# A change to a kernel

A Trainium2 kernel in raw Bass for eight cores. Each change is traced through the code before it is run; then its result is given, and at the end why.

## The inputs

From the reference program:

~~~python
kernel_name = 'mk_recurrent_d1_jaxref_1024_4e6351'
~~~

The reference program's inputs, by name, type and shape, before any split over the cores:

~~~text
L0_attn_x: float32 [2, 8192, 1024]
L0_attn_Wq: float32 [1024, 1024]
L0_attn_bq: float32 [1024]
L0_attn_Wk: float32 [1024, 1024]
L0_attn_bk: float32 [1024]
L0_attn_Wv: float32 [1024, 1024]
L0_attn_bv: float32 [1024]
L0_attn_Wo: float32 [1024, 1024]
L0_attn_bo: float32 [1024]
L0_ffn_W_fc: float32 [4096, 1024]
L0_ffn_ln_w: float32 [4096]
L0_ffn_ln_b: float32 [4096]
L0_ffn_W_proj: float32 [1024, 4096]
~~~

## The kernel

This version passes the check below. Parts that the changes do not touch are left out, as marked.

~~~python
import numpy as np
from contextlib import ExitStack
import ml_dtypes
import concourse.bass as bass
import concourse.mybir as mybir
F32 = mybir.dt.float32
BF16 = mybir.dt.bfloat16
AF = mybir.ActivationFunctionType
ALU = mybir.AluOpType
AXX = mybir.AxisListType.X
D = 1024
HP = 8
FF = 4096
HCN = FF // 128
SEQ = 8192
NG = SEQ // 512
# ... lines 17 to 19 left out
def build():
    nc = bass.Bass("TRN2", target_bir_lowering=False)
    def inp(name, shape, dt=F32):
        return nc.dram_tensor(name, shape, dt, kind="ExternalInput").ap()
    x_kv = inp("x_kv", [SEQ, D])
    Wq_p = inp("Wq_p", [D, D])
    Wk_p = inp("Wk_p", [D, D])
    Wv = inp("Wv", [D, D])
    Wo = inp("Wo", [D, D])
    bq_c = inp("bq_c", [128, 8])
    bk_c = inp("bk_c", [128, 8])
    bv_c = inp("bv_c", [128, 8])
# ... lines 32 to 34 left out
    lnw_i = inp("lnw", [128, HCN])
    lnb_i = inp("lnb", [128, HCN])
    tabk = inp("tabk", [NG, 128, 4096], BF16)
    tabq = inp("tabq", [4, 128, 4096], BF16)
    ind_i = inp("ind", [128, 1024], BF16)
    mask_i = inp("mask", [128, 512], BF16)
    y = nc.dram_tensor("y", [OWN, D], F32, kind="ExternalOutput").ap()
    K_dram = nc.dram_tensor("K_dram", [HP, 128, SEQ], BF16).ap()
    V_dram = nc.dram_tensor("V_dram", [HP, 128, 64 * 192], BF16).ap()
# ... lines 44 to 49 left out
    S = nc.alloc_semaphore
# ... lines 51 to 54 left out
    masks = sb("masks", [128, 512], BF16)
    bqc = sb("bqc", [128, 8])
    bkc = sb("bkc", [128, 8])
    bvc = sb("bvc", [128, 8])
    lnwc = sb("lnwc", [128, HCN])
    lnbc = sb("lnbc", [128, HCN])
    uacc = sb("uacc", [16, 4])
    udiag = sb("udiag", [16, 16])
    bias8 = sb("bias8", [128, 8])
    gsum = sb("gsum", [128, 64])
    gs2 = sb("gs2", [128, 2])
    thr = sb("thr", [128, 4])
    Q_sb = sb("Q_sb", [128, HP * OWN], BF16)
    psS = [es.enter_context(nc.psum_tensor(f"psS{i}", [128, 1024], F32)) for i in range(2)]
    pb = [es.enter_context(nc.psum_tensor(f"pb{i}", [128, 512], F32)) for i in range(4)]
# ... lines 70 to 91 stand in the diff
    rst = [sbA(f"rst{i}", [128, 4]) for i in range(2)]
    esA.close()
    esW = ExitStack()
    acc1 = esW.enter_context(nc.sbuf_tensor("acc1", [128, D], F32))
    acc0 = esW.enter_context(nc.sbuf_tensor("acc0", [128, D], F32))
    zb = [esW.enter_context(nc.sbuf_tensor(f"zb{i}", [128, D], F32)) for i in range(3)]
    wo_sb = esW.enter_context(nc.sbuf_tensor("wo_sb", [128, 8 * D], BF16))
    esB = ExitStack()
    sbB = lambda name, shape, dt=F32: esB.enter_context(nc.sbuf_tensor(name, shape, dt))
    xn5 = sbB("xn5", [128, 4 * 4096], BF16)
    wfc = [sbB(f"wfc{i}", [128, D], BF16) for i in range(3)]
    zst = [sbB(f"zst{i}", [128, 512]) for i in range(4)]
    wfb = [sbB(f"wfb{i}", [128, D]) for i in range(3)]
# ... lines 105 to 118 left out
    t1 = [sbD(f"t1{i}", [128, 512]) for i in range(2)]
    hsq = [sbD(f"hsq{i}", [128, D], BF16) for i in range(2)]
    hs = sbD("hs", [128, D])
    hs1 = sbD("hs1", [128, 256])
    hq1 = sbD("hq1", [128, 512])
    xf = [sbD(f"xf{i}", [128, D]) for i in range(2)]
    out = [sbD(f"out{i}", [128, D]) for i in range(2)]
    meanc = sbD("meanc", [128, 16])
    negmu = sbD("negmu", [128, 16])
    varc = sbD("varc", [128, 16])
    rstdc = sbD("rstdc", [128, 16])
    bob = sbD("bob", [128, D])
    esD.close()
# ... lines 132 to 137 stand in the diff
    q_x = [S(f"q_x{i}") for i in range(4)]
    s_bst = S("bn_stats_done")
    s_mv = S("mean_var_done")
    s_lnv = S("ln_of_var")
    s_rst = S("rstd_done")
    s_xn = S("x_normed")
    s_tr = S("x_transposed")
    s_xev = S("xnT_copied")
    s_xo = S("own_xnT_kept")
    q_xn = S("q_xn")
    q_tab = [S("q_tab0"), S("q_tab1")]
    s_k = S("qk_projected")
    s_kev = S("qk_copied")
    s_m = S("rope_products")
    s_rope = S("rotated")
    s_sq = S("squared")
    s_ind = S("norms_summed")
    s_uk = S("k_norms_maxed")
    s_uq = S("q_norms_maxed")
    q_ko = [S("q_ko0"), S("q_ko1")]
    s_v = S("v_projected")
    s_vev = S("v_copied")
    q_vo = [S("q_vo0"), S("q_vo1")]
    q_g = [S("q_g0"), S("q_g1")]
    s_gabs = S("gabs_summed")
    s_gd = S("gamma_dve")
    s_gp = S("gamma_pe")
    s_bd = S("bound_dve")
# ... lines 166 to 206 left out
    KU = lambda g, p: 4 * g + 4 * (g // 4) + p
    QU = lambda s, p: 20 * s + 16 + p
    NU = 80
    NST = [16 * s + 10 for s in range(4)]
    UNITS = [(q, s) for q in range(8) for s in range(4)]
    G0 = [0]
    for q, s in UNITS:
        G0.append(G0[-1] + NST[s])
    NSTEP = G0[-1]
# ... lines 216 to 227 left out
    for G in range(NSTEP):
        u, k = STEPS[G][0], G - G0[STEPS[G][0]]
        at = G + 2 if u == 0 else max(G + 2, G0[u] + 4 + k // 2)
        AV1[at].append(G)
        AV2[at + 1].append(G)
    NB = 4 * HCN
# ... lines 234 to 236 left out
    for G in range(NSTEP):
        k, n = G - G0[STEPS[G][0]], FILL[-1]
        if G < hold or k < 2 or 4 <= k < 7 or len(STEPS[G][3]) == 2:
            more = 0
        elif k < 4:
            more = 2 * k - 2
        else:
            more = 2 if n % 16 < 8 or n % 8 in (0, 3, 6) else 1
        more = min(more, 8 - n % 8, 8 * (NB + 1) - n)
        FILL.append(n + more)
        if more and (n + more) % 8 == 0:
# ... lines 248 to 254 left out
    for u in range(31):
        at = max(at, G0[u + 1] + 2)
# ... lines 257 to 261 left out
    for G in range(NSTEP):
# ... lines 263 to 276 left out
        PREP[G] = todo.pop(0)
        if not todo:
            ends.append(G)
    assert len(ORDER) == 64 and not todo
    TILE_AT = [ORDER.index(j) for j in range(64)]
    FREE_AT = {G0[4 * q + 3] + min(16 * r + 15, NST[3] - 1): (q + 1, r) for q in range(7) for r in range(4)}
    tr_ps = [psS[0][:, 0:512].bitcast(BF16), psS[0][:, 512:1024].bitcast(BF16)]
    kA, kB = psS[1][:, 0:512], psS[1][:, 512:1024]
    v0, v1 = pb[0], pb[1]
    ku, qu = pb[2], pb[3]
    cA, cB = pb[0], pb[1]
    fps = [pb[2], pb[3]]
# ... lines 289 to 294 stand in the diff
        e.wait_ge(s_xo, NG)
        e.wait_ge(s_gabs, 64)
        e.wait_ge(s_uk, 2 * NG)
        e.wait_ge(s_bd, 4)
        e.wait_ge(s_gd, 3)
        e.wait_ge(q_ko[0], 16 * 32)
        e.wait_ge(q_ko[1], 16 * 32)
        e.wait_ge(q_vo[0], 16 * 8)
        e.wait_ge(q_vo[1], 16 * 8)
        e.wait_ge(q_xn, 16 * 4)
    def attn_over(e):
        e.wait_ge(s_pv, NSTEP)
# ... lines 307 to 316 left out
    def sync_program(e):
        def load_x(g, sub):
            if g:
                e.wait_ge(s_xn, 4 * (g - 1) + sub + 1)
            r0 = 512 * g + 128 * sub
            e.dma_start(out=xt[:, sub * D:(sub + 1) * D], in_=x_kv[r0:r0 + 128, :]).then_inc(q_x[sub], 16)
        def load_tab(t):
            s, r = divmod(t, 5)
            if t >= 2:
                e.wait_ge(s_rope, 4 * (t - 1))
            src = tabq[s] if r == 4 else tabk[4 * s + r]
            e.dma_start(out=tab[t % 2][:], in_=src).then_inc(q_tab[t % 2], 16)
        def store_k(g, p):
            n = 4 * g + p
# ... lines 331 to 349 stand in the diff
            if g + 2 < NG:
                load_x(g + 2, 0)
                load_x(g + 2, 1)
            store_k(g, 1)
            if g + 2 < NG:
                load_x(g + 2, 2)
                load_x(g + 2, 3)
            store_k(g, 2)
# ... lines 358 to 376 stand in the diff
            for n in BLOCKS_AT.get(G, []):
                hc, tt = divmod(n, 4)
                e.wait_ge(s_zc, n + 1)
                e.dma_start(out=z_dram[hc, :, tt * 512:(tt + 1) * 512], in_=zst[n % 4][:]).then_inc(q_z[n % 4], 16)
            if G in FREE_AT:
                e.wait_ge(s_pv, G + 1)
                load_kv(*FREE_AT[G])
        ffn1_over(e)
        prep_over(e)
        for i in range(8):
            e.dma_start(out=wpp[:].rearrange("p (c n) -> p c n", c=HCN)[:, 4 * i:4 * i + 4, :],
                        in_=wp_dram.rearrange("c p n -> p c n")[:, 4 * i:4 * i + 4, :]).then_inc(q_w2, 16)
# ... lines 389 to 400 left out
                load_xf(tc + 2)
        e.wait_ge(q_y[0], 16 * 8)
        e.wait_ge(q_y[1], 16 * 8)
    def gpsimd_program(e):
        e.memset(identb[:], 0.0).then_inc(s_const, 1)
        e.wait_ge(s_const, 1)
        e.affine_select(out=identb[:], in_=identb[:], compare_op=ALU.not_equal, fill=1.0, base=0,
                        pattern=[[-1, 128]], channel_multiplier=1)
        e.memset(epscol[:], LN_EPS)
        e.memset(uacc[:], 0.0).then_inc(s_const, 1)
        wv = lambda w: w.rearrange("(c p) n -> p c n", p=128)
        wsv = lambda w: w[:].rearrange("p (c n) -> p c n", c=8)
# ... lines 413 to 421 stand in the diff
            ms = e.memset(Vst[i][:].rearrange("p (c v) -> p c v", v=192)[:, :, 64:128], 1.0)
        ms.then_inc(s_const, 1)
        def load_g(j):
            if j >= 2:
                e.wait_ge(s_gabs, j - 1)
            src = WfT[j] if j < 32 else WpT[j - 32]
            e.dma_start(out=gt[j % 2][:], in_=src).then_inc(q_g[j % 2], 16)
        for g in range(NG):
            s, k = divmod(g, 4)
            e.wait_ge(s_xev, 4 * g + 1)
            if k == 0 and s >= 2:
                e.wait_ge(s_k, QU(s - 2, 3) + 1)
                e.wait_ge(q_xn, 16 * (s - 1))
            e.tensor_copy(out=xo[s % 2][:].rearrange("p (f t) -> p f t", f=8)[:, :, 128 * k:128 * (k + 1)],
                          in_=xnT[g % 2][:].rearrange("p (f t) -> p f t", f=8)[:, :, 0:128]).then_inc(s_xo, 1)
# ... lines 437 to 443 stand in the diff
            j = ORDER[n]
            src = WfT[j] if j < HCN else WpT[j - HCN]
            e.dma_start(out=wfb[n % 3][:], in_=src).then_inc(q_wf[n % 3], 16)
        e.memset(acc1[:], 0.0)
        e.memset(acc0[:], 0.0).then_inc(s_const, 1)
        load_w(0)
        load_w(1)
        load_w(2)
        for n in range(64):
            e.wait_ge(s_tern, n + 1)
            if n + 3 < 64:
                load_w(n + 3)
# ... lines 456 to 473 left out
    def tensor_program(e):
        e.wait_ge(s_const, 2)
        def transpose_x(g, sub):
            w = 4 * g + sub
            e.wait_ge(s_xn, w + 1)
            if w >= 2:
                e.wait_ge(s_xev, w - 1)
            for fc in range(8):
                tr = e.transpose(tr_ps[w % 2][:, fc * 128:(fc + 1) * 128], xnb[w % 2][:, fc * 128:(fc + 1) * 128],
                                 identb[:])
            tr.then_inc(s_tr, 1)
        def project_k(g, p):
            u = KU(g, p)
            if p == 0:
                e.wait_ge(s_xev, 4 * (g + 1))
            if g == 0:
                e.wait_ge(q_wk[p], 16)
            if u:
                e.wait_ge(s_kev, 2 * (u - 1) if p == 0 and g % 4 == 0 else 2 * u)
            for ab, bank in ((0, kA), (1, kB)):
                for fc in range(8):
                    c = fc * D + 256 * p + 128 * ab
                    mm = e.matmul(bank, Wk_sb[:, c:c + 128], xnT[g % 2][:, fc * 512:(fc + 1) * 512],
                                  start=(fc == 0), stop=(fc == 7))
            mm.then_inc(s_k, 1)
        def project_q(s, p):
            u = QU(s, p)
            banks = (kA, kB) if p % 2 == 0 else (v0[:], v1[:])
            if p == 0:
                e.wait_ge(s_xo, 4 * (s + 1))
# ... lines 504 to 510 stand in the diff
                for fc in range(8):
                    c = fc * D + 256 * p + 128 * ab
                    mm = e.matmul(banks[ab], Wq_sb[:, c:c + 128], xo[s % 2][:, fc * 512:(fc + 1) * 512],
                                  start=(fc == 0), stop=(fc == 7))
            mm.then_inc(s_k, 1)
        def project_v(g, sub):
            v = 4 * g + sub
            if v == 0:
                e.wait_ge(q_wv, 16)
            if v:
# ... lines 521 to 526 stand in the diff
                                  Wv_sb[:, fc * D + 512 * half:fc * D + 512 * (half + 1)],
                                  start=(fc == 0), stop=(fc == 7))
            mm.then_inc(s_v, 1)
        def norms(u, p, bank):
            e.wait_ge(s_sq, u + 1)
            e.matmul(bank[:], ind_s[:, 128 * p:128 * (p + 1)], sq[u % 2][:, 0:512], start=(p == 0), stop=False)
            e.matmul(bank[:], ind_s[:, 512 + 128 * p:512 + 128 * (p + 1)], sq[u % 2][:, 512:1024],
# ... lines 534 to 583 stand in the diff
                e.wait_ge(s_ex, G - 1)
            if parts[0][0] == 16 * s:
                e.wait_ge(q_kv[s], 32 * (q + 1))
            b = psS[G % 2]
            qc = q * OWN + s * 512
            for kc, a, o in parts:
                w = 512 - 128 * a
                e.matmul(b[:, o:o + w], Ksb[0:64, 128 * kc:128 * (kc + 1)], Q_sb[0:64, qc + 128 * a:qc + 512],
                         start=True, stop=True)
                mm = e.matmul(b[:, 512 + o:512 + o + w], Ksb[64:128, 128 * kc:128 * (kc + 1)],
                              Q_sb[64:128, qc + 128 * a:qc + 512], start=True, stop=True, tile_position=(64, 0))
            mm.then_inc(s_S, 1)
# ... lines 596 to 601 stand in the diff
                    e.wait_ge(s_ex, H + 1)
                if H == G0[u] and u:
                    e.wait_ge(s_ue, u)
            P = Pb[H % 5]
            first = H == G0[u] and not second
            for n, (kc, a, o) in enumerate(parts):
                last = H == G0[u + 1] - 1 and second and n == len(parts) - 1
                w = 512 - 128 * a
                wA, wB = Vsb[:, 192 * kc:192 * kc + 128], Vsb[:, 192 * kc + 64:192 * kc + 192]
                pA, pB = P[:, o:o + w], P[:, 512 + o:512 + o + w]
                oA, oB = cA[:, 128 * a:512], cB[:, 128 * a:512]
                if kind == 0:
                    e.matmul(oA, wA[0:64], pA[0:64], start=first, stop=last)
                    mm = e.matmul(oB, wB[64:128], pB[64:128], start=first, stop=last, tile_position=(64, 0))
                else:
                    e.matmul(oB, wB[0:64], pB[0:64], start=first, stop=last)
                    mm = e.matmul(oA, wA[64:128], pA[64:128], start=first, stop=last, tile_position=(64, 0))
            mm.then_inc(s_pv if second else s_r1, 1)
# ... lines 620 to 625 stand in the diff
                    e.wait_ge(s_tern, TILE_AT[hc] + 1)
                if n >= 2:
                    e.wait_ge(s_zc, n - 1)
            mm = e.matmul(fps[n % 2][:], wfc[hc % 3][0:64, fc * 128:(fc + 1) * 128],
                          xn5[0:64, tt * 4096 + fc * 512:tt * 4096 + (fc + 1) * 512], start=(fc == 0), stop=False)
            if fc == 7:
                mm.then_inc(s_fl, 1)
        def ffn_high(n, fc):
            hc, tt = divmod(n, 4)
            if fc == 0:
                e.wait_ge(s_fl, n + 1)
            mm = e.matmul(fps[n % 2][:], wfc[hc % 3][64:128, fc * 128:(fc + 1) * 128],
                          xn5[64:128, tt * 4096 + fc * 512:tt * 4096 + (fc + 1) * 512], start=False, stop=(fc == 7),
# ... lines 639 to 656 left out
        for G in range(NSTEP + 4):
# ... lines 658 to 663 left out
            for H in AV2[G]:
                weigh(H, G % 2, True)
            for H in AV1[G]:
                weigh(H, G % 2, False)
# ... lines 668 to 715 left out
        def stats(b):
            e.wait_ge(s_hr, 2 * (b + 1))
            if b == 0:
                e.wait_ge(s_ue, 32)
            else:
                e.wait_ge(s_sd, 4 * b)
            for t in range(2):
                c = 2 * b + t
                e.matmul(stp[:, c:c + 1], hs1[:, 128 * t:128 * (t + 1)], ones_f[:, 0:1], start=True, stop=True)
                e.matmul(stp[:, 16 + c:17 + c], hq1[:, 128 * t:128 * (t + 1)], ones_f[:, 0:1],
                         start=True, stop=False)
                mm = e.matmul(stp[:, 16 + c:17 + c], hq1[:, 256 + 128 * t:256 + 128 * (t + 1)], ones_f[:, 0:1],
                              start=False, stop=True)
            mm.then_inc(s_st, 1)
        out_proj(0)
        out_proj(1)
        for i in range(8):
# ... lines 733 to 736 left out
            if i == 6:
                stats(0)
# ... lines 739 to 748 left out
        for b in range(1, 8):
            for i in range(4):
                ffn_out(4 * b + i, list(range(8)))
                if i == 1:
                    stats(b)
# ... lines 754 to 757 left out
    def scalar_program(e):
        e.wait_ge(s_const, 2)
        def rstd(g):
            e.wait_ge(s_mv, 4 * (g + 1))
            if g:
                e.wait_ge(s_rst, g)
            if g >= 2:
                e.wait_ge(s_xn, 4 * (g - 1))
            e.activation(out=lnv[:], in_=mv[g % 2][:].rearrange("p (s k) -> p s k", k=2)[:, :, 1], func=AF.Ln,
                         bias=epscol[:]).then_inc(s_lnv, 1)
            e.wait_ge(s_lnv, g + 1)
            e.activation(out=rst[g % 2][:], in_=lnv[:], func=AF.Exp, scale=-0.5).then_inc(s_rst, 1)
        def copy_x(g, sub):
            w = 4 * g + sub
            e.wait_ge(s_tr, w + 1)
            if sub == 0 and g >= 2:
                e.wait_ge(s_xo, g - 1)
            e.copy(out=xnT[g % 2][:].rearrange("p (f t) -> p f t", f=8)[:, :, sub * 128:(sub + 1) * 128],
                   in_=tr_ps[w % 2].rearrange("p (f t) -> p f t", f=8)).then_inc(s_xev, 1)
        def copy_qk(u, p, banks, bias):
            e.wait_ge(s_k, u + 1)
            if u >= 2:
                e.wait_ge(s_m, u - 1)
            for ab in range(2):
                e.activation(out=kab[u % 2][:, 512 * ab:512 * (ab + 1)], in_=banks[ab], func=AF.Identity,
                             bias=bias[:, 2 * p + ab:2 * p + ab + 1]).then_inc(s_kev, 1)
        def copy_v(g, sub):
            v = 4 * g + sub
            e.wait_ge(s_v, v + 1)
            if sub == 0 and g >= 2:
                e.wait_ge(q_vo[g % 2], 16 * (g // 2))
            for half, bank in ((0, v0), (1, v1)):
                dst = Vst[g % 2][:].rearrange("p (q c k d) -> p q c k d", q=8, c=4, k=3)
                e.copy(out=dst[:, 4 * half:4 * half + 4, sub, 0:3:2, :],
                       in_=bank[:].rearrange("p (q k d) -> p q k d", q=4, k=2)).then_inc(s_vev, 1)
        def gabs(j):
            e.wait_ge(q_g[j % 2], 16 * (j // 2 + 1))
            if j:
                e.wait_ge(s_gabs, j)
            e.activation(out=gjunk[:], in_=gt[j % 2][:], func=AF.Abs, accum_out=gsum[:, j:j + 1]).then_inc(s_gabs, 1)
# ... lines 798 to 837 stand in the diff
            if G >= 5:
                e.wait_ge(s_pv, G - 4)
            e.activation(out=Pb[G % 5][:], in_=psS[G % 2][:], func=AF.Exp, scale=0.125,
                         bias=bias8[:, q:q + 1]).then_inc(s_ex, 1)
        def gelu(k):
            b, i = divmod(k, 8)
            h = hT[b % 2][:, 1024 * i:1024 * (i + 1)]
            e.wait_ge(q_zb[k % 3], 16 * (k // 3 + 1))
            if i == 0 and b >= 2:
                e.wait_ge(s_pj, 4 * (b - 1))
                e.wait_ge(s_ha, 8 * (b - 1))
            e.activation(out=h, in_=zb[k % 3][:], func=AF.Gelu).then_inc(s_gelu, 1)
            if k == 0:
# ... lines 851 to 872 left out
        for b in range(8):
            more = b + 1 < 8
            if more:
# ... lines 876 to 879 left out
            if more:
# ... lines 881 to 883 left out
            if more:
# ... lines 885 to 888 left out
    def vector_program(e):
        e.wait_ge(s_const, 2)
        def stats(g):
            for sub in range(4):
                w = 4 * g + sub
                e.wait_ge(q_x[sub], 16 * (g + 1))
                if w >= 4:
                    e.wait_ge(s_mv, w - 3)
                for hf in range(2):
                    e.bn_stats(out=bst[:, 12 * sub + 6 * hf:12 * sub + 6 * hf + 6],
                               in_=xt[:, sub * D + 512 * hf:sub * D + 512 * (hf + 1)]).then_inc(s_bst, 1)
            for sub in range(4):
                w = 4 * g + sub
                e.wait_ge(s_bst, 2 * w + 2)
                if sub == 0 and g >= 2:
                    e.wait_ge(s_rst, g - 1)
                e.bn_aggr(out=mv[g % 2][:, 2 * sub:2 * sub + 2],
                          in_=bst[:, 12 * sub:12 * sub + 12]).then_inc(s_mv, 1)
        def normalise(g, sub):
            w = 4 * g + sub
            e.wait_ge(s_rst, g + 1)
            if w >= 2:
                e.wait_ge(s_tr, w - 1)
            e.tensor_scalar(out=xnb[w % 2][:], in0=xt[:, sub * D:(sub + 1) * D], scalar1=mv[g % 2][:, 2 * sub:2 * sub + 1],
                            scalar2=rst[g % 2][:, sub:sub + 1], op0=ALU.subtract, op1=ALU.mult).then_inc(s_xn, 1)
        def rotate(u, p, t, dst):
            k = kab[u % 2]
            tp = tab[t % 2][:, 1024 * p:1024 * (p + 1)]
            if p == 0:
                e.wait_ge(q_tab[t % 2], 16 * (t // 2 + 1))
            e.wait_ge(s_kev, 2 * u + 2)
            if u:
                e.wait_ge(s_rope, u)
# ... lines 922 to 927 left out
            e.tensor_sub(dst, pa[:].rearrange("p (k t) -> p k t", k=2),
                         pbb[:].rearrange("p (k t) -> p k t", k=2)).then_inc(s_rope, 1)
            e.wait_ge(s_rope, u + 1)
            if u >= 2:
                e.wait_ge(s_ind, u - 1)
            e.tensor_mul(sq[u % 2][:].rearrange("p (k t) -> p k t", k=2), dst, dst).then_inc(s_sq, 1)
        def rotate_k(g, p):
            n = 4 * g + p
            if n >= 2:
                e.wait_ge(q_ko[n % 2], 16 * (n // 2))
            rotate(KU(g, p), p, g + g // 4, kr[n % 2][:].rearrange("p (k t) -> p k t", k=2))
        def rotate_q(s, p):
            rotate(QU(s, p), p, 5 * s + 4,
                   Q_sb[:].rearrange("p (k f t) -> p f k t", k=2, f=4)[:, p, :, s * 512:(s + 1) * 512])
        def max_k(g):
            e.wait_ge(s_ind, KU(g, 3) + 1)
            e.reduce_max(uacc[:, 2:3], ku[0:16, :], axis=AXX).then_inc(s_uk, 1)
            e.wait_ge(s_uk, 2 * g + 1)
            e.tensor_max(uacc[:, 0:1], uacc[:, 0:1], uacc[:, 2:3]).then_inc(s_uk, 1)
        def max_q(s):
            e.wait_ge(s_ind, QU(s, 3) + 1)
            e.reduce_max(uacc[:, 3:4], qu[0:16, :], axis=AXX).then_inc(s_uq, 1)
            e.wait_ge(s_uq, 2 * s + 1)
            e.tensor_max(uacc[:, 1:2], uacc[:, 1:2], uacc[:, 3:4]).then_inc(s_uq, 1)
# ... lines 952 to 963 stand in the diff
                normalise(g + 1, 1)
            rotate_k(g, 1)
            if more:
                normalise(g + 1, 2)
                normalise(g + 1, 3)
            rotate_k(g, 2)
            rotate_k(g, 3)
            if g % 4 == 3:
                s = g // 4
                rotate_q(s, 0)
# ... lines 974 to 980 stand in the diff
        e.wait_ge(s_bd, 1)
        e.tensor_scalar_mul(udiag[:], identb[0:16, 0:16], uacc[:, 2:3]).then_inc(s_bd, 1)
        e.wait_ge(s_gabs, 64)
        e.reduce_sum(gs2[:], gsum[:].rearrange("p (w j) -> p w j", w=2), axis=AXX).then_inc(s_gd, 1)
        e.wait_ge(s_bp, 1)
        e.reduce_max(bias8[:], pb[2][:, 0:16].rearrange("p (q h) -> p q h", h=2), axis=AXX).then_inc(s_bd, 1)
        e.wait_ge(s_gp, 1)
        e.tensor_scalar(out=thr[:, 0:2], in0=pb[3][:, 0:2], scalar1=0.5 / (D * FF), scalar2=0.5 * ABS_EPS,
                        op0=ALU.mult, op1=ALU.add).then_inc(s_gd, 1)
        e.wait_ge(s_gd, 2)
# ... lines 991 to 997 stand in the diff
            c = 2 * sum(o < HCN for o in ORDER[:n]) + 5 * sum(o >= HCN for o in ORDER[:n])
            if i == 0:
                e.wait_ge(q_wf[b], 16 * (n // 3 + 1))
                if n:
                    e.wait_ge(s_tern, n)
                e.tensor_scalar(out=ta[:], in0=wfb[b][:], scalar1=thr[:, w:w + 1], scalar2=None,
                                op0=ALU.is_gt).then_inc(s_tn, 1)
            elif i == 1:
                e.tensor_scalar(out=tb[:], in0=wfb[b][:], scalar1=thr[:, 2 + w:3 + w], scalar2=None,
                                op0=ALU.is_lt).then_inc(s_tn, 1)
            elif i == 2 and w == 0:
                e.wait_ge(s_tn, c + 2)
# ... lines 1010 to 1015 left out
            elif i == 3:
# ... lines 1017 to 1021 left out
                e.tensor_scalar_mul(wpo[hc % 2][:], ta[:], lnwc[:, hc:hc + 1]).then_inc(s_tn, 1)
            elif i == 4:
                e.wait_ge(s_tn, c + 3)
                e.scalar_tensor_tensor(out=acc0[:], in0=ta[:], scalar=lnbc[:, hc:hc + 1], in1=acc0[:],
# ... lines 1026 to 1029 left out
        def unit_copy(u):
            e.wait_ge(s_pv, G0[u + 1])
# ... lines 1032 to 1035 left out
        def unit_end(u, i):
# ... lines 1037 to 1052 left out
                e.wait_ge(s_nr, 12 * u + i - 2)
                e.tensor_mul(x[:, c], x[:, c], r[:, c]).then_inc(s_nr, 1)
            else:
                e.wait_ge(s_nr, 12 * u + i - 2)
                e.tensor_scalar_add(Q_sb[:, qc:qc + 128], x[:, c], bvc[:, q:q + 1]).then_inc(s_nr, 1)
        def ffn_copy(n):
            e.wait_ge(s_f, n + 1)
            if n >= 4:
                e.wait_ge(q_z[n % 4], 16 * (n // 4))
            e.tensor_copy(out=zst[n % 4][:], in_=fps[n % 2][:]).then_inc(s_zc, 1)
        def c_copy(i):
            a = (acc1, acc0)[i // 2]
            e.wait_ge(s_cp, i + 1)
# ... lines 1066 to 1071 stand in the diff
                unit_copy(u - 1)
            if DIAG[G]:
                kc, a, o = parts[-1]
                i, np2 = parts[0][0] % 4, len(parts)
                e.wait_ge(s_ex, G + 1)
                P = Pb[G % 5][:].rearrange("p (h t) -> p h t", h=2)
                if np2 == 1:
                    P = P[:, :, 0:128]
                    m = masks[:, 128 * i:128 * (i + 1)].rearrange("p (h t) -> p h t", h=1).broadcast_to([128, 2, 128])
                elif a == 3:
                    P = P.rearrange("p h (k t) -> p h k t", t=128)[:, :, 0:4:3, :]
                    m = masks[:, 128 * i:128 * (i + 1)].rearrange("p (h k t) -> p h k t", h=1, k=1
                                                                  ).broadcast_to([128, 2, 2, 128])
                else:
                    P = P.rearrange("p h (k t) -> p h k t", t=128)[:, :, 0:4:2, :]
                    m = masks[:, 128 * i:128 * (i + 2)].rearrange("p (h k t) -> p h k t", h=1, k=2
# ... lines 1088 to 1161 left out
        for b in range(8):
            more = b + 1 < 8
            if more:
# ... lines 1165 to 1169 left out
            if more:
# ... lines 1171 to 1174 left out
            if more:
# ... lines 1176 to 1181 left out
            if more:
# ... lines 1183 to 1192 left out
def kv_rows(m):
    rows = []
    for g in range(NG):
# ... lines 1196 to 1198 left out
def own_rows(m):
    return np.concatenate([np.arange((4 * g + m) * 128, (4 * g + m + 1) * 128) for g in range(NG)])
# ... lines 1201 to 1210 left out
def prep_core(inp, c):
# ... lines 1212 to 1225 left out
    return {
        "x_kv": np.ascontiguousarray(x[b][rows]),
        "Wq_p": np.ascontiguousarray(f("L0_attn_Wq")[:, perm]),
        "Wk_p": np.ascontiguousarray(f("L0_attn_Wk")[:, perm]),
        "Wv": f("L0_attn_Wv"),
        "Wo": f("L0_attn_Wo"),
        "bq_c": np.ascontiguousarray(f("L0_attn_bq")[perm].reshape(8, 128).T),
        "bk_c": np.ascontiguousarray(f("L0_attn_bk")[perm].reshape(8, 128).T),
        "bv_c": np.ascontiguousarray(f("L0_attn_bv").reshape(8, 128).T),
# ... lines 1235 to 1249 left out
def kernel(**inputs):
# ... lines 1251 to 1253 left out
    res = run_bass_kernel_spmd(nc, in_maps, core_ids=list(range(8)))
# ... lines 1255 to 1259 left out
~~~

## The check

Each version is built for the chip and then run in the instruction-level simulator with its race detector on. The run must end, and the outputs must be finite and agree with the reference within bounds. A version can fail by a data race, a semaphore race, a deadlock, NaN or inf, wrong values, a read of memory that it has not written, or a refusal by the build. The simulator fills memory that was never written with NaN and refuses most reads of bytes that still belong to an earlier tile.

## Change 1, to the kernel above

~~~diff
--- before.py
+++ after.py
@@ -70,22 +70,22 @@
     esA = ExitStack()
     sbA = lambda name, shape, dt=F32: esA.enter_context(nc.sbuf_tensor(name, shape, dt))
     ind_s = sbA("ind_s", [128, 1024], BF16)
+    sq = [sbA(f"sq{i}", [128, 1024], BF16) for i in range(2)]
+    kr = [sbA(f"kr{i}", [128, 1024], BF16) for i in range(2)]
+    kab = [sbA(f"kab{i}", [128, 1024], BF16) for i in range(2)]
+    Vst = [sbA(f"Vst{i}", [128, 8 * 4 * 192], BF16) for i in range(2)]
+    Wv_sb = sbA("Wv_sb", [128, 8 * D], BF16)
+    xnT = [sbA(f"xnT{i}", [128, 8 * 512], BF16) for i in range(2)]
+    Wq_sb = sbA("Wq_sb", [128, 8 * D], BF16)
+    xo = [sbA(f"xo{i}", [128, 8 * 512], BF16) for i in range(2)]
+    xt = sbA("xt", [128, 4 * D])
     Wk_sb = sbA("Wk_sb", [128, 8 * D], BF16)
-    Wv_sb = sbA("Wv_sb", [128, 8 * D], BF16)
-    Wq_sb = sbA("Wq_sb", [128, 8 * D], BF16)
-    xt = sbA("xt", [128, 4 * D])
+    gt = [sbA(f"gt{i}", [128, D]) for i in range(2)]
     xnb = [sbA(f"xnb{i}", [128, D], BF16) for i in range(2)]
-    xnT = [sbA(f"xnT{i}", [128, 8 * 512], BF16) for i in range(2)]
-    xo = [sbA(f"xo{i}", [128, 8 * 512], BF16) for i in range(2)]
-    tab = [sbA(f"tab{i}", [128, 4096], BF16) for i in range(2)]
-    kab = [sbA(f"kab{i}", [128, 1024], BF16) for i in range(2)]
+    gjunk = sbA("gjunk", [128, D], BF16)
     pa = sbA("pa", [128, 1024], BF16)
     pbb = sbA("pbb", [128, 1024], BF16)
-    kr = [sbA(f"kr{i}", [128, 1024], BF16) for i in range(2)]
-    sq = [sbA(f"sq{i}", [128, 1024], BF16) for i in range(2)]
-    Vst = [sbA(f"Vst{i}", [128, 8 * 4 * 192], BF16) for i in range(2)]
-    gt = [sbA(f"gt{i}", [128, D]) for i in range(2)]
-    gjunk = sbA("gjunk", [128, D], BF16)
+    tab = [sbA(f"tab{i}", [128, 4096], BF16) for i in range(2)]
     bst = sbA("bst", [128, 4 * 2 * 6])
     mv = [sbA(f"mv{i}", [128, 8]) for i in range(2)]
     lnv = sbA("lnv", [128, 4])
@@ -132,6 +132,7 @@
     esW.close()
     s_const = S("const_by_gpsimd")
     q_const = S("q_const")
+    q_c0 = S("q_const_of_projections")
     q_wk = [S(f"q_wk{i}") for i in range(4)]
     q_wv = S("q_wv")
     q_wq = S("q_wq")
@@ -289,6 +290,7 @@
     ops = [pb[2][:], pb[3][:], psS[0][:, 0:512], psS[0][:, 512:1024]]
     stp, sqp = pb[0], pb[1][:, 0:512]
     wop = [psS[1][:, 0:512], psS[1][:, 512:1024]]
+    GABS = [range(0)] * 2 + [range(5 * (g - 2), min(5 * (g - 1), 64)) for g in range(2, NG)]
     def proj_over(e):
         e.wait_ge(s_ind, NU)
         e.wait_ge(s_vev, 8 * NG)
@@ -331,19 +333,19 @@
             e.wait_ge(s_rope, KU(g, p) + 1)
             e.dma_start(out=K_dram.rearrange("(r f) p c -> f p r c", f=4)[p][:, :, g * 512:(g + 1) * 512],
                         in_=kr[n % 2][:].rearrange("p (r c) -> p r c", r=2)).then_inc(q_ko[n % 2], 16)
+        def store_v(g):
+            e.wait_ge(s_vev, 8 * (g + 1))
+            e.dma_start(out=V_dram.rearrange("q p (c v) -> p q c v", v=192)[:, :, 4 * g:4 * g + 4, :],
+                        in_=Vst[g % 2][:].rearrange("p (q c v) -> p q c v", q=8, c=4)).then_inc(q_vo[g % 2], 16)
         for sub in range(4):
             load_x(0, sub)
-        e.dma_start(out=bkc[:], in_=bk_c).then_inc(q_const, 16)
-        e.dma_start(out=bqc[:], in_=bq_c).then_inc(q_const, 16)
-        e.dma_start(out=ind_s[:], in_=ind_i).then_inc(q_const, 16)
+        e.dma_start(out=bkc[:], in_=bk_c).then_inc(q_c0, 16)
+        e.dma_start(out=bqc[:], in_=bq_c).then_inc(q_c0, 16)
         load_tab(0)
+        e.dma_start(out=ind_s[:], in_=ind_i).then_inc(q_c0, 16)
         for sub in range(4):
             load_x(1, sub)
         load_tab(1)
-        e.dma_start(out=bvc[:], in_=bv_c).then_inc(q_const, 16)
-        e.dma_start(out=lnwc[:], in_=lnw_i).then_inc(q_const, 16)
-        e.dma_start(out=lnbc[:], in_=lnb_i).then_inc(q_const, 16)
-        e.dma_start(out=masks[:], in_=mask_i).then_inc(q_const, 16)
         for g in range(NG):
             t = g + g // 4
             store_k(g, 0)
@@ -358,19 +360,33 @@
             store_k(g, 3)
             if t + 2 < 20:
                 load_tab(t + 2)
-            e.wait_ge(s_vev, 8 * (g + 1))
-            e.dma_start(out=V_dram.rearrange("q p (c v) -> p q c v", v=192)[:, :, 4 * g:4 * g + 4, :],
-                        in_=Vst[g % 2][:].rearrange("p (q c v) -> p q c v", q=8, c=4)).then_inc(q_vo[g % 2], 16)
+            if g == NG - 1:
+                break
+            if g == 2:
+                e.dma_start(out=bvc[:], in_=bv_c).then_inc(q_const, 16)
+                e.dma_start(out=lnwc[:], in_=lnw_i).then_inc(q_const, 16)
+                e.dma_start(out=lnbc[:], in_=lnb_i).then_inc(q_const, 16)
+                e.dma_start(out=masks[:], in_=mask_i).then_inc(q_const, 16)
+            store_v(g)
             if g % 4 == 3 and t + 3 < 20:
                 load_tab(t + 3)
-        proj_over(e)
         def load_kv(q, r):
             e.dma_start(out=Ksb[:, 2048 * r:2048 * (r + 1)],
                         in_=K_dram[q, :, 2048 * r:2048 * (r + 1)]).then_inc(q_kv[r], 16)
             e.dma_start(out=Vsb[:, 16 * 192 * r:16 * 192 * (r + 1)],
                         in_=V_dram[q, :, 16 * 192 * r:16 * 192 * (r + 1)]).then_inc(q_kv[r], 16)
+        e.wait_ge(s_xn, 4 * NG)
+        e.wait_ge(s_tr, 4 * NG)
+        e.wait_ge(s_k, KU(NG - 1, 3) + 1)
+        e.wait_ge(s_gabs, 64)
         for r in range(4):
+            if r == 3:
+                store_v(NG - 1)
+            for i in range(2):
+                e.wait_ge(q_ko[i], 16 * 8 * (r + 1))
+                e.wait_ge(q_vo[i], 16 * 2 * (r + 1))
             load_kv(0, r)
+        proj_over(e)
         for tt in range(4):
             e.dma_start(out=xn5[:, 4096 * tt:4096 * (tt + 1)], in_=xn_dram[tt]).then_inc(q_xt, 16)
         for G in range(NSTEP):
@@ -413,9 +429,7 @@
         for p in range(4):
             e.dma_start(out=wsv(Wk_sb)[:, :, 256 * p:256 * (p + 1)],
                         in_=wv(Wk_p)[:, :, 256 * p:256 * (p + 1)]).then_inc(q_wk[p], 16)
-            if p == 0:
-                e.dma_start(out=wsv(Wv_sb), in_=wv(Wv)).then_inc(q_wv, 16)
-        e.dma_start(out=wsv(Wq_sb), in_=wv(Wq_p)).then_inc(q_wq, 16)
+        e.dma_start(out=wsv(Wv_sb), in_=wv(Wv)).then_inc(q_wv, 16)
         e.memset(ones_f[:], 1.0)
         e.memset(ones_b[:], 1.0)
         for i in range(2):
@@ -437,7 +451,9 @@
             if k == 3:
                 e.wait_ge(s_xo, 4 * (s + 1))
                 e.dma_start(out=xn_dram[s], in_=xo[s % 2][:]).then_inc(q_xn, 16)
-            for j in range(4 * g, 4 * g + 4):
+            if g == 1:
+                e.dma_start(out=wsv(Wq_sb), in_=wv(Wq_p)).then_inc(q_wq, 16)
+            for j in GABS[g]:
                 load_g(j)
         proj_over(e)
         def load_w(n):
@@ -504,7 +520,7 @@
                 e.wait_ge(q_wq, 16)
                 e.wait_ge(s_kev, 2 * u)
             elif p == 1:
-                e.wait_ge(s_vev, 8 * (4 * s + 4))
+                e.wait_ge(s_vev, 8 * (4 * s + 4) if s < 3 else 8 * (NG - 1))
             else:
                 e.wait_ge(s_kev, 2 * (u - 1))
             for ab in range(2):
@@ -521,6 +537,8 @@
                 e.wait_ge(s_vev, 2 * v)
             if sub == 0 and g and g % 4 == 0:
                 e.wait_ge(s_kev, 2 * (QU(g // 4 - 1, 3) + 1))
+            if sub == 0 and g == NG - 1:
+                e.wait_ge(s_kev, 2 * (QU(3, 3) + 1))
             for fc in range(8):
                 for half, bank in ((0, v0), (1, v1)):
                     mm = e.matmul(bank[:], xnT[g % 2][:, fc * 512 + sub * 128:fc * 512 + (sub + 1) * 128],
@@ -534,50 +552,83 @@
                      start=False, stop=(p == 3)).then_inc(s_ind, 1)
         for sub in range(4):
             transpose_x(0, sub)
-        e.wait_ge(q_const, 16 * 7)
-        for g in range(NG):
-            more = g + 1 < NG
+        for p in range(4):
+            project_k(0, p)
+            if p == 1:
+                e.wait_ge(q_c0, 16 * 3)
+            if p:
+                norms(KU(0, p - 1), p - 1, ku)
+        for sub in range(4):
+            transpose_x(1, sub)
+        norms(KU(0, 3), 3, ku)
+        for p in range(4):
+            project_k(1, p)
+            if p == 1:
+                e.wait_ge(s_uk, 2)
+            if p:
+                norms(KU(1, p - 1), p - 1, ku)
+        for sub in range(4):
+            project_v(0, sub)
+        for sub in range(4):
+            transpose_x(2, sub)
+            project_v(1, sub)
+        for g in range(2, NG - 1):
             project_k(g, 0)
+            if g % 4 == 0:
+                norms(QU(g // 4 - 1, 2), 2, qu)
             project_v(g, 0)
-            if g and g % 4 != 0:
-                norms(KU(g - 1, 3), 3, ku)
+            norms(*((QU(g // 4 - 1, 3), 3, qu) if g % 4 == 0 else (KU(g - 1, 3), 3, ku)))
             project_k(g, 1)
-            if more:
-                transpose_x(g + 1, 0)
+            transpose_x(g + 1, 0)
             project_v(g, 1)
-            if g:
-                e.wait_ge(s_uk, 2 * g)
+            e.wait_ge(s_uk, 2 * g)
             norms(KU(g, 0), 0, ku)
-            if more:
-                transpose_x(g + 1, 1)
+            transpose_x(g + 1, 1)
             project_k(g, 2)
             norms(KU(g, 1), 1, ku)
-            if more:
-                transpose_x(g + 1, 2)
+            transpose_x(g + 1, 2)
             project_v(g, 2)
-            if more:
-                transpose_x(g + 1, 3)
+            transpose_x(g + 1, 3)
             project_k(g, 3)
             norms(KU(g, 2), 2, ku)
             project_v(g, 3)
             if g % 4 == 3:
                 s = g // 4
-                if s:
-                    e.wait_ge(s_uq, 2 * s)
                 project_q(s, 0)
                 norms(KU(g, 3), 3, ku)
                 project_q(s, 1)
+                project_q(s, 2)
+                if s:
+                    e.wait_ge(s_uq, 2 * s)
                 norms(QU(s, 0), 0, qu)
-                project_q(s, 2)
+                project_q(s, 3)
                 norms(QU(s, 1), 1, qu)
-                project_q(s, 3)
-                norms(QU(s, 2), 2, qu)
-                norms(QU(s, 3), 3, qu)
+        g = NG - 1
+        for p in range(4):
+            project_k(g, p)
+            if p == 1:
+                e.wait_ge(s_uk, 2 * g)
+            norms(*((KU(g, p - 1), p - 1, ku) if p else (KU(g - 1, 3), 3, ku)))
+        project_q(3, 0)
+        norms(KU(g, 3), 3, ku)
+        project_q(3, 1)
+        project_q(3, 2)
+        e.wait_ge(s_uq, 6)
+        norms(QU(3, 0), 0, qu)
+        project_q(3, 3)
+        norms(QU(3, 1), 1, qu)
+        project_v(g, 0)
+        norms(QU(3, 2), 2, qu)
+        project_v(g, 1)
+        norms(QU(3, 3), 3, qu)
+        project_v(g, 2)
         e.wait_ge(s_bd, 2)
         e.matmul(pb[2][:, 0:16], ones_f[0:16, :], udiag[:], start=True, stop=True).then_inc(s_bp, 1)
         e.wait_ge(s_gd, 1)
         e.matmul(pb[3][:, 0:2], ones_f[:], gs2[:], start=True, stop=True).then_inc(s_gp, 1)
-        proj_over(e)
+        project_v(g, 3)
+        e.wait_ge(s_xev, 4 * NG)
+        e.wait_ge(s_kev, 2 * NU)
         def scores(G):
             u, q, s, parts = STEPS[G]
             if G >= 2:
@@ -596,6 +647,8 @@
         def weigh(H, kind, second):
             u, q, s, parts = STEPS[H]
             if not second:
+                if H == 0:
+                    e.wait_ge(s_vev, 8 * NG)
                 if DIAG[H]:
                     e.wait_ge(s_mask, NDIAG[H + 1])
                 else:
@@ -620,6 +673,9 @@
         def ffn_low(n, fc):
             hc, tt = divmod(n, 4)
             if fc == 0:
+                if n == 0:
+                    e.wait_ge(s_bd, 4)
+                    e.wait_ge(s_gd, 3)
                 if hc == 0:
                     e.wait_ge(q_xt, 16 * 4)
                 if tt == 0:
@@ -798,40 +854,62 @@
         rstd(0)
         for sub in range(4):
             copy_x(0, sub)
-        e.wait_ge(q_const, 16 * 7)
+        e.wait_ge(q_c0, 16 * 3)
         e.wait_ge(s_const, 3)
-        for g in range(NG):
-            more = g + 1 < NG
+        copy_qk(KU(0, 0), 0, (kA, kB), bkc)
+        rstd(1)
+        for p in range(1, 4):
+            copy_qk(KU(0, p), p, (kA, kB), bkc)
+        for sub in range(4):
+            copy_x(1, sub)
+        copy_qk(KU(1, 0), 0, (kA, kB), bkc)
+        rstd(2)
+        for p in range(1, 4):
+            copy_qk(KU(1, p), p, (kA, kB), bkc)
+        for sub in range(4):
+            copy_v(0, sub)
+        for sub in range(4):
+            copy_x(2, sub)
+            copy_v(1, sub)
+        for g in range(2, NG - 1):
+            js = list(GABS[g])
             copy_qk(KU(g, 0), 0, (kA, kB), bkc)
-            if more:
-                rstd(g + 1)
+            rstd(g + 1)
             copy_v(g, 0)
-            gabs(4 * g)
+            gabs(js[0])
             copy_qk(KU(g, 1), 1, (kA, kB), bkc)
-            if more:
-                copy_x(g + 1, 0)
+            copy_x(g + 1, 0)
             copy_v(g, 1)
-            if more:
-                copy_x(g + 1, 1)
-            gabs(4 * g + 1)
+            copy_x(g + 1, 1)
+            gabs(js[1])
             copy_qk(KU(g, 2), 2, (kA, kB), bkc)
-            if more:
-                copy_x(g + 1, 2)
+            copy_x(g + 1, 2)
             copy_v(g, 2)
-            if more:
-                copy_x(g + 1, 3)
-            gabs(4 * g + 2)
+            copy_x(g + 1, 3)
+            gabs(js[2])
             copy_qk(KU(g, 3), 3, (kA, kB), bkc)
             copy_v(g, 3)
-            gabs(4 * g + 3)
+            for j in js[3:]:
+                gabs(j)
             if g % 4 == 3:
                 for p in range(4):
                     copy_qk(QU(g // 4, p), p, (kA, kB) if p % 2 == 0 else (v0[:], v1[:]), bqc)
+        g = NG - 1
+        for p in range(4):
+            copy_qk(KU(g, p), p, (kA, kB), bkc)
+        for p in range(4):
+            copy_qk(QU(3, p), p, (kA, kB) if p % 2 == 0 else (v0[:], v1[:]), bqc)
+        for sub in range(3):
+            copy_v(g, sub)
         e.wait_ge(s_bd, 3)
         e.activation(out=bias8[:], in_=bias8[:], func=AF.Ln).then_inc(s_ba, 1)
         e.wait_ge(s_ba, 1)
         e.activation(out=bias8[:], in_=bias8[:], func=AF.Exp, scale=0.5).then_inc(s_ba, 1)
-        proj_over(e)
+        copy_v(NG - 1, 3)
+        e.wait_ge(s_tr, 4 * NG)
+        e.wait_ge(s_gabs, 64)
+        e.wait_ge(s_rope, NU)
+        e.wait_ge(s_bd, 4)
         for G in range(NSTEP):
             q = STEPS[G][1]
             e.wait_ge(s_S, G + 1)
@@ -952,12 +1030,33 @@
         stats(0)
         for sub in range(4):
             normalise(0, sub)
-        for g in range(NG):
+        stats(1)
+        rotate_k(0, 0)
+        rotate_k(0, 1)
+        normalise(1, 0)
+        normalise(1, 1)
+        rotate_k(0, 2)
+        normalise(1, 2)
+        normalise(1, 3)
+        rotate_k(0, 3)
+        stats(2)
+        rotate_k(1, 0)
+        max_k(0)
+        rotate_k(1, 1)
+        rotate_k(1, 2)
+        normalise(2, 0)
+        normalise(2, 1)
+        rotate_k(1, 3)
+        normalise(2, 2)
+        normalise(2, 3)
+        for g in range(2, NG):
             more = g + 1 < NG
             if more:
                 stats(g + 1)
             rotate_k(g, 0)
-            if g and g % 4 != 0:
+            if g % 4 == 0:
+                max_q(g // 4 - 1)
+            else:
                 max_k(g - 1)
             if more:
                 normalise(g + 1, 0)
@@ -974,7 +1073,7 @@
                 max_k(g)
                 for p in range(1, 4):
                     rotate_q(s, p)
-                max_q(s)
+        max_q(3)
         e.wait_ge(s_uk, 2 * NG)
         e.wait_ge(s_uq, 8)
         e.tensor_mul(uacc[:, 2:3], uacc[:, 0:1], uacc[:, 1:2]).then_inc(s_bd, 1)
@@ -991,7 +1090,7 @@
         e.tensor_scalar_mul(thr[:, 2:4], thr[:, 0:2], -1.0).then_inc(s_gd, 1)
         e.wait_ge(s_ba, 2)
         e.tensor_scalar_mul(bias8[:], bias8[:], -0.125).then_inc(s_bd, 1)
-        proj_over(e)
+        e.wait_ge(q_const, 16 * 4)
         def ternary(n, i):
             j = ORDER[n]
             w, hc, b = j // HCN, j % HCN, n % 3
@@ -1066,6 +1165,8 @@
             e.tensor_copy(out=a[:, 512 * (i % 2):512 * (i % 2) + 512], in_=fps[i % 2][:]).then_inc(s_cc, 1)
         for G in range(NSTEP):
             u, q, s, parts = STEPS[G]
+            if G == G0[1]:
+                proj_over(e)
             for n in BLOCKS_AT.get(G, []):
                 ffn_copy(n)
             if u and G == G0[u] + 1:
~~~

### Trace

1. Hunks in order.
 - Lines 70–91: the esA tensors (`sq`, `kr`, `Vst`, `Wv_sb`, `xt`, `Wk_sb`, `gt`, `tab` and so on) are reordered; names and sizes stay.
 - Semaphore `q_c0` is new.
 - Table `GABS` is new.
 - Sync prologue: `bkc`, `bqc`, `ind_s` move to `q_c0`; the four other constants move to g == 2 on `q_const`; `store_v` becomes a function.
 - Sync loop end: `store_v(g)` for g < 15, `break` at 15; then direct waits, staged `load_kv(0, r)`, with `proj_over` after them.
 - GpSimd: the loads of `Wv_sb` and `Wq_sb` move; `load_g` follows `GABS`.
 - PE: `project_q` p == 1 wait, `project_v` wait at g = 15, a new prologue order for groups 0 to 2, a new epilogue, `proj_over` replaced by narrower waits, extra waits in `weigh` and `ffn_low`.
 - ScalarE and VectorE: matching prologues and epilogues; VectorE's `proj_over` moves to `G == G0[1]`.

2. Layout. Is the moved memory safe for early loads? In bytes per partition esA runs: `ind_s` 2048, `sq` to 6144, `kr` to 10240, `kab` to 14336, `Vst` to 38912, `Wv_sb` to 55296, `xnT` to 71680, `Wq_sb` to 88064, `xo` to 104448, `xt` to 120832, `Wk_sb` to 137216, `gt` to 145408, `xnb` to 149504, `gjunk` to 151552, `pa` and `pbb` to 155648. The later stack reaches 96256 after `wfb`. The declarations of `Ksb`, `Vsb` and `Pb` are left out, so their offsets are not settled here. If they start at 104448, `Ksb` and `Vsb` (16384 + 24576 bytes) end with `gt`, which fits the waits on `s_xn`, `s_k`, `s_tr` and `s_gabs`. Total size does not change.

3. `GABS`. Does it cover 64 columns? g = 2 gives 0–4, g = 13 gives 55–59, g = 14 gives 60–63, g = 15 starts at 65 and ends at 64, so it is empty. ScalarE runs g = 2..14, and `js` has at least four entries there. The 64 increments of `s_gabs` exist.

4. Constants. `q_c0` gets three increments of 16, and both waiters ask for `16 * 3`. `q_const` has four printed, and VectorE waits `16 * 4`. Any further `q_const` user in left-out lines is not visible. These close on the printed lines.

5. Staged loads. `load_kv(0, r)` reads groups 4r to 4r+3. Each group puts two stores on each `q_ko`, hence `16 * 8 * (r + 1)`; two V stores per `q_vo`, hence `16 * 2 * (r + 1)`. Could a later store's partial count meet the wait? `rotate_k` waits for `q_ko[n % 2]` at `16 * (n // 2)` before refilling, so one store per semaphore is in flight. The DMA page's warning on shared semaphores is answered.

6. Prologue progress, group 0. VectorE order: stats(0), four normalise, stats(1), `rotate_k(0, 0)`, `rotate_k(0, 1)`, normalise (1,0) and (1,1), `rotate_k(0, 2)`, normalise (1,2) and (1,3), `rotate_k(0, 3)`, stats(2). PE: `project_k(0, 3)` needs `s_kev` 6, so `copy_qk` for u = 2, which needs rotation 0's products. `norms` for u = 2 needs `rotate_k(0, 2)`, which needs `s_ind` 1 and `q_ko[0]` at 16. Sync issues `store_k(0, 0)` at `s_rope` 1, so that passes. normalise(1,2) needs `s_tr` 5, which PE reaches after `norms(KU(0, 2))`. `rotate_k(0, 3)` needs `q_ko[1]` at 16; `store_k(0, 1)` comes after `load_x(2, 1)`, which needs `s_xn` 6, already given. Group 0 gets through, and `store_k(0, 2)` and `store_k(0, 3)` follow.

7. Sync after `store_k(0, 3)`: `load_tab(2)` waits `s_rope` 4, passes. g = 0 is neither 15 nor 2, so `store_v(0)` comes next: `e.wait_ge(s_vev, 8 * (g + 1))`, that is 8. Only after it does iteration g = 1 begin with `store_k(1, 0)`. Who raises `s_vev` to 8? The four `copy_v(0, sub)`, two each, each after `s_v` from PE's `project_v(0, sub)`.

8. Where does PE now issue `project_v(0, sub)`? After this loop:
 `project_k(1, p)` ... `if p: norms(KU(1, p - 1), p - 1, ku)`.
 At p = 3 it issues `norms(KU(1, 2), 2, ku)`, u = 6, which waits `s_sq` 7. That increment belongs to `rotate_k(1, 2)` on VectorE, the seventh rotation.

9. What does `rotate_k(1, 2)` wait for? n = 4·1 + 2 = 6, so `e.wait_ge(q_ko[n % 2], 16 * (n // 2))` is `q_ko[0]` ≥ 48. The stores on `q_ko[0]` are n = 0, 2, 4, giving 16, 32, 48. Store n = 4 is `store_k(1, 0)`, which stands behind `store_v(0)` on the sync queue. Could another store supply the third 16? `q_ko` is incremented only in `store_k`, and n = 0 and n = 2 give just 32.

10. The cycle therefore closes: sync waits in `store_v(0)` for `s_vev` 8; that needs PE's `project_v(0, ·)`; PE stands before it in `norms(KU(1, 2))` for `s_sq` 7; VectorE stands in `rotate_k(1, 2)` for `q_ko[0]` 48; that needs sync to pass `store_v(0)`. Does ScalarE offer a way out? It has `copy_v(0, ·)` after all four `copy_qk(1, p)`, and these wait on `s_v` anyway. In the earlier order `project_v(0, ·)` was issued before `project_k(1, 0)`, so this edge did not point back.

11. Check that earlier group-1 steps do arrive there. `rotate_k(1, 0)`, n = 4, needs `q_ko[0]` 32, satisfied by n = 0 and 2. `max_k(0)` needs `s_ind` 4, given. `rotate_k(1, 1)`, n = 5, needs `q_ko[1]` 32, satisfied by n = 1 and 3. stats(2) has its `load_x(2, ·)`. So the run reaches the cycle without an earlier stop on the printed lines.

12. Remaining places. PE's narrower waits cover the banks: `s_xev` 64 for `psS[0]`, `s_kev` 160 for `psS[1]`, `s_vev` 128 before `weigh(0)` uses `pb[0]` and `pb[1]`, and `s_bd` 4 with `s_gd` 3 before `fps`. `project_v(15, 0)` waits `s_kev` for all Q units before overwriting `v0` and `v1`.

13. Weighing: the cycle of steps 7–10 uses only in-order waits and fixed counts, so it holds on every schedule and comes in the second group, long before any overlay of memory is used. The forecast is a hang.

Verdict before the run: it deadlocks (chance of passing: 3 in 100).

### Result

The version deadlocked.

~~~text
DeadlockException: Deadlock detected!
simulate(): machine quiescent with 5 timeline(s) still parked — deadlock:
  Core 0: DVE waits for SP, SP waits for ACT, ACT waits for PE, PE waits for DVE.
  Core 0: DVE is stuck at I-24023 (EventSemaphore, just before kernel.py:1000): q_ko0 (Sem132) is 32 and must be >= 48. SP I-84 (DMACopy, kernel.py:334) would add 16, but comes 3 instructions after I-81, where SP is stuck; 29 more instructions would add to it.
  Core 0: SP is stuck at I-81 (EventSemaphore, just before kernel.py:338): v_copied (Sem135) is 0 and must be >= 8. ACT I-19265 (TensorCopy, kernel.py:847) would add 1, but comes 1 instruction after I-19264, where ACT is stuck; 127 more instructions would add to it.
  Core 0: ACT is stuck at I-19264 (EventSemaphore, just before kernel.py:847): v_projected (Sem134) is 0 and must be >= 1. PE I-1104 (Matmult, kernel.py:544) would add 1, but comes 19 instructions after I-1085, where PE is stuck; 63 more instructions would add to it.
  Core 0: PE is stuck at I-1085 (EventSemaphore, just before kernel.py:550): squared (Sem128) is 6 and must be >= 7. DVE I-24033 (TensorTensor, kernel.py:1011) would add 1, but comes 10 instructions after I-24023, where DVE is stuck; 73 more instructions would add to it.
  Core 0: PL is stuck at I-28933 (EventSemaphore, just before kernel.py:449): xnT_copied (Sem119) is 8 and must be >= 9. ACT I-19278 (TensorCopy, kernel.py:831) would add 1, but comes 14 instructions after I-19264, where ACT is stuck; 55 more instructions would add to it.
~~~

## Trying a fix

Step 10 found this cycle: SP I-81 holds `store_v(0)` for `v_copied` 8, ACT waits for `v_projected` 1, PE for `squared` 7, and DVE for `q_ko0` 48, whose third 16 is the store at SP I-84. The first V store must follow group 1's K stores.

~~~diff
--- before.py
+++ after.py
@@ -368,5 +368,8 @@
                 e.dma_start(out=lnbc[:], in_=lnb_i).then_inc(q_const, 16)
                 e.dma_start(out=masks[:], in_=mask_i).then_inc(q_const, 16)
-            store_v(g)
+            if g == 1:
+                store_v(0)
+            if g:
+                store_v(g)
             if g % 4 == 3 and t + 3 < 20:
                 load_tab(t + 3)
~~~

`store_k(1, 0)` now follows group 0 directly, so `q_ko[0]` reaches 48 and PE gets to `project_v(0, 0)`. `store_v(0)` still precedes `store_v(1)` and is issued before `copy_v(2, 0)` needs its 16 on `q_vo[0]`; all V totals stay. `load_x(3, 0)` and `load_x(3, 1)` need only normalise steps that stand before `rotate_k(1, 3)`. The main risk is a race in the overlaid memory that the hang hid, since the offsets of `Ksb`, `Vsb` and `Pb` are not printed. Chance of passing: 86 in 100.

The patched version passed the check.

The run confirms that the hang is gone and that no race hides behind it in the simulator; the patched version was not run on a chip. The patch cures the fault. "must follow group 1's K stores" is too strong: `store_k(1, 0)` alone has to come first. The patch gives up an earlier V store for group 0. By the printed order, issuing `project_v(0, sub)` on PE between `project_k(1, 3)` and `norms(KU(1, 2), 2, ku)` would also break the cycle; this was not run. Placed before `project_k(1, 3)` it would stick, since `project_v(0, 1)` needs `copy_v(0, 0)`, which stands on ScalarE behind the copy of that projection.

## Why change 1 failed

The rule comes from the code: each queue's waits block what follows in program order. Before the change, of group 1's work only the input stage (loads, statistics, normalising, transposes and the copies of these) stood ahead of `project_v(0, 3)` and its copy, so `s_vev` could reach 8 without a projection, rotation or K store of group 1. The same waits execute on a chip, so it would hang too, an unsatisfiable set of semaphore waits in the Trainium skill's "Debugging Trainium Hangs".

The trace in hindsight. The forecast was right. Steps 7 to 10 decided it and hold. Step 6's claim that group 0 gets through is borne out by VectorE standing in `rotate_k(1, 2)`.

Step 2 rested on an assumed start of 104448 for `Ksb` and `Vsb`, whose declarations are left out, and step 4 on unseen `q_const` users; step 6 touched `s_m`, whose increments are left out. The patched version keeps this layout and the `16 * 4` wait and passes, so in the simulator none of these unseen parts hides a fault; the assumed start itself is not confirmed by that. The trace named no second fault, and the run showed none.

To carry over. When one engine's work on a group is moved behind the next group's, walk every other queue's program order, the DMA-issuing queue included, and check that no wait on the postponed work stands before an instruction that must run before the postponed work can be reached.
